# A change to a kernel

A Trainium2 kernel in raw Bass. Each change is traced through the code before it is run; then its result is given, and at the end why.

## The inputs

From the reference program:

~~~python
kernel_name = 'mk_decoder_preln_d1_seqx_r8_d09ab9'
~~~

The reference program's inputs, by name, type and shape:

~~~text
x: float32 [32, 64, 256]
ctx_512: float32 [32, 64, 64]
L0_attn_ln_q_g: float32 [256]
L0_attn_ln_q_b: float32 [256]
L0_attn_Wq: float32 [256, 256]
L0_attn_bq: float32 [256]
L0_attn_ln_kv_g: float32 [256]
L0_attn_ln_kv_b: float32 [256]
L0_attn_Wkv: float32 [256, 512]
L0_attn_bkv: float32 [512]
L0_attn_ln_h_g: float32 [16]
L0_attn_ln_h_b: float32 [16]
L0_attn_Wo: float32 [256, 256]
L0_attn_bo: float32 [256]
L0_xattn_Wq: float32 [2048, 256]
L0_xattn_w_kc_q: float32 [16, 128, 192]
L0_xattn_w_kc_kv: float32 [16, 128, 64]
L0_xattn_W_qr: float32 [16, 192, 64]
L0_xattn_W_kr: float32 [16, 64, 64]
L0_xattn_Wo: float32 [256, 2048]
L0_ffn_Wr: float32 [256, 8]
L0_ffn_Wg: float32 [8, 256, 256]
L0_ffn_Wu: float32 [8, 256, 256]
L0_ffn_Wd: float32 [8, 256, 256]
~~~

## The kernel

This version passes the check below. Parts that the changes do not touch are left out, as marked.

~~~python
from contextlib import ExitStack
import numpy as np
import concourse.bass as bass
from concourse import mybir
F32 = mybir.dt.float32
F32R = mybir.dt.float32r
I32 = mybir.dt.int32
U32 = mybir.dt.uint32
ALU = mybir.AluOpType
ACT = mybir.ActivationFunctionType
AX = mybir.AxisListType.X
EPS = 1e-5
B, S, D = 32, 64, 256
P = 128
NT = B * S // P
KD = D // P
H, HD = 16, 16
NP = H // 2
VW = 2 * HD + 2
XH, XK, XC, XQ = 16, 128, 64, 192
# ... lines 21 to 29 left out
def constants():
# ... lines 31 to 39 left out
    ang = ((p % S).astype(np.float32)[:, None] * f[None, :]).astype(np.float32).astype(np.float64)
# ... lines 41 to 44 left out
    a = np.repeat(angles(p % S, XC), 2, axis=1)
    c["kvc"] = np.cos(a)
    c["kvs"] = np.sin(a) * np.where(np.arange(XC) < XC // 2, -1.0, 1.0)
    a = np.repeat(angles(np.arange(S), XQ), 2, axis=1)
    t = np.zeros((P, 3, 4, S))
# ... lines 50 to 55 left out
    c["before"] = np.tile((i[None, :] < i[:, None]).astype(np.float64).reshape(1, -1), (P, 1))
# ... lines 57 to 63 left out
class Waits:
    def __init__(self, engine):
        self.engine, self.passed = engine, {}
    def wait_ge(self, sem, n):
        if n > self.passed.get(sem.name, 0):
            self.engine.wait_ge(sem, n)
            self.passed[sem.name] = n
class Space:
    def __init__(self, nc, start):
        self.nc, self.at = nc, start
# ... lines 74 to 110 left out
def decoder(nc, a, const_dram, const_at, out):
    with ExitStack() as ctx:
        ctx.enter_context(nc.allow_non_contiguous_dma(reason="small parameter vectors"))
        sem = lambda name: ctx.enter_context(nc.semaphore(name))
        banks = ctx.enter_context(nc.psum_tensor("bank", [P, 8 * 512], F32))
        bank = [banks[:, 512 * i:512 * i + 512] for i in range(8)]
# ... lines 117 to 128 left out
        ssb = [keep(f"ssb{i}", [P, 512]) for i in range(2)]
# ... lines 130 to 178 left out
        kvT = w2("kvT", [P, 8, XC])
# ... lines 180 to 193 left out
        before = s4("before", [P, 5, E])
# ... lines 195 to 213 left out
        row = s4("row", [1, sum(TILES)], I32)
        kept = Space(nc, s4.at)
        kvr = kept("kvr", [P, 8, XC])
# ... lines 217 to 219 left out
        qc = a2("qc", [P, NP, 512])
# ... lines 221 to 223 left out
        kvt = a2("kvt", [P, 8, XC])
# ... lines 225 to 235 left out
        wkv_s = s2("wkv_s", [P, XH, XC])
        woT = s2("woT", [P, 2, 4, D])
        whi = Space(nc, split_at)("whi", [P, E * WE], F32R)
        low = Space(nc, after_scores)
        wlo = low("wlo", [P, E * WE], F32R)
        wraw = Space(nc, after_scores)("wraw", [P, E * WE])
        s6 = Space(nc, keep.at + 4 * E * WE)
        xs = [s6(f"xs{i}", [P, D]) for i in range(4)]
        txh = [s6(f"txh{i}", [P, KD, P], F32R) for i in range(3)]
        txl = [s6(f"txl{i}", [P, KD, P], F32R) for i in range(3)]
        sg = [s6(f"sg{i}", [P, F]) for i in range(2)]
        gu = [s6(f"gu{i}", [P, F]) for i in range(2)]
        thh = [s6(f"thh{i}", [P, KF, P], F32R) for i in range(2)]
        thl = [s6(f"thl{i}", [P, KF, P], F32R) for i in range(2)]
        assert s6.at <= after_folds
        s7 = Space(nc, s4.at)
        ys = [s7(f"ys{i}", [P, D]) for i in range(4)]
        gb = [s7(f"gb{i}", [P, D]) for i in range(8)]
        assert s7.at <= after_scores
        slots = [nc.dram_tensor(f"slots{i}", (ROWS[i], D), F32, kind="Internal").ap() for i in range(2)]
        d_cst, d_x0, d_x1, d_w1, d_ln = sem("d_cst"), sem("d_x0"), sem("d_x1"), sem("d_w1"), sem("d_ln")
        d_brow, d_hcol, d_wo1, d_stage, d_keys, d_outs = sem("d_brow"), sem("d_hcol"), sem("d_wo1"), sem("d_stage"), sem("d_keys"), sem("d_outs")
        d_ctx, d_wr, d_out = sem("d_ctx"), sem("d_wr"), sem("d_out")
        d_wexp = [sem(f"d_wexp{i}") for i in range(E // 2)]
        d_fill, d_scat = sem("d_fill"), sem("d_scat")
        d_xs, d_ys, d_gb = ([sem(f"d_{n}{i}") for i in range(k)] for n, k in (("xs", 4), ("ys", 4), ("gb", 8)))
        s_phase = sem("phase")
        s_zero, s_ones = sem("vbd_zero"), sem("vbd_ones")
        s_bwide, s_w1, s_kcol, s_bias, s_crow, s_csplit = (
            sem("bwide_made"), sem("w1_split"), sem("kcol_made"), sem("bias_rows"), sem("crow_made"), sem("crow_split"))
        s_w1h, s_crh = sem("w1_high"), sem("crow_high")
        s_cvps, s_cvT, s_obps, s_borow = sem("value_bias_T"), sem("cvT_made"), sem("out_bias"), sem("borow_made")
        s_stat, s_mv, s_var, s_top, s_rstd, s_xhat = (
            sem("stat"), sem("mv"), sem("var"), sem("top"), sem("rstd"), sem("xhat"))
        s_xhatT, s_xth, s_xtl, s_hscale = sem("xhatT"), sem("xth"), sem("xtl"), sem("hscale_rows")
        s_qk, s_qkb, s_p01, s_p23, s_rot = sem("qk"), sem("qkb"), sem("p01"), sem("p23"), sem("rot")
        s_hsum, s_cent, s_sq, s_proj, s_val, s_hss, s_hvar = (
            sem("hsum"), sem("centred"), sem("sq"), sem("proj"), sem("values"), sem("hss"), sem("hvar"))
        s_newt, s_yn2, s_yn, s_ynT, s_keys = sem("newton"), sem("hscale"), sem("yn"), sem("ynT"), sem("keys")
        s_S, s_maxs, s_nmax, s_ex, s_exT, s_exs, s_av = (
            sem("S"), sem("maxs"), sem("nmax"), sem("ex"), sem("exT"), sem("exs"), sem("av"))
        s_rden, s_an, s_xb, s_anT, s_aT, s_po, s_resid = (
            sem("rden"), sem("an"), sem("xb"), sem("anT"), sem("aT"), sem("attn_out"), sem("resid"))
        s_kTp, s_kT, s_fps, s_fh, s_fold = (
# ... lines 280 to 287 stand in the diff
            sem("c_sum"), sem("c_inv"), sem("c_exn"), sem("c_ctxv"), sem("c_norm"), sem("c_out"), sem("c_x"))
        w_hi, w_lo = sem("w_high"), sem("w_low")
        r_route, r_rstd, r_xhat, r_xT, r_xTs, r_log, r_exp, r_pos, r_table = (
            sem("route"), sem("r_rstd"), sem("r_xhat"), sem("r_xT"), sem("r_xTs"), sem("r_logits"), sem("r_exp"), sem("r_pos"),
            sem("r_table"))
        r_tab = sem("r_tab")
        t_xT, t_xh, t_xl, t_proj, t_silu, t_gu, t_hT, t_hh, t_hl, t_down, t_y, t_comb = (
            sem("t_xT"), sem("t_xhigh"), sem("t_xlow"), sem("t_proj"), sem("t_silu"), sem("t_gu"), sem("t_hT"), sem("t_hhigh"),
            sem("t_hlow"), sem("t_down"), sem("t_y"), sem("t_comb"))
        def part_of(i):
            return int(i >= FIRST[1])
        RUNS = {i: range(i, min(i + 8, FIRST[q] + TILES[q])) for q in range(2) for i in range(FIRST[q], FIRST[q] + TILES[q], 8)}
        def load_run(e, table, run, most):
            return nc.values_load_multi_w_load_instructions(
                table[0:1, run[0]:run[-1] + 1], engines=[e.engine], min_val=0, max_val=most,
                skip_runtime_bounds_check_because="the table's rows and experts are bounded by the shapes")[1]
        RK = 24
        ROUTE_AT = {"stats": 6, "norm": 7, "T": 9, "logits": 10, "max": 10, "exp": 11, "rank": 11, "pos": 12, "slots": 13}
        AHEAD = 6
        ROUTE_LAST = {"stats": 0, "norm": 2, "T": 4, "logits": 6, "max": 6, "exp": 8, "rank": 9, "pos": 13, "slots": 14}
        RANK_PARTS = 4
        COMBINE_AT = TILES[0] + 5
        def mm(e, o, l, r, start, stop):
            return e.matmul(o, l, r, start=start, stop=stop, skip_group_check=True)
        def mm3(e, o, lh, ll, rh, rl, start, stop):
            mm(e, o, lh, rh, start, False)
            mm(e, o, lh, rl, False, False)
            return mm(e, o, ll, rh, False, stop)
        def transposes(e, pairs):
            for o, i in pairs:
                last = e.transpose(o, i, ident)
            return last
        tile = lambda t, n=1: x[:, t * D:(t + n) * D]
        x3 = x[:, :].rearrange("p (t d) -> p t d", d=D)
        half_cols = lambda c: slice(256 * (c % 2), 256 * (c % 2) + 256)
        ln_tiles = lambda g: slice((0, 2, 8)[g], (2, 8, NT)[g])
        ln_group = lambda c: 0 if c == 0 else 1 if c < 4 else 2
        cols = lambda c, t: slice(256 * (c % 2) + t * P, 256 * (c % 2) + (t + 1) * P)
        wide = lambda v: v[:, :].rearrange("p (h o) -> p h o", o=1).broadcast_to([P, 64, HD])
        qk_pair = qkb[:, :, :].rearrange("p t (h f two) -> p (t h) f two", f=8, two=2)
        qk_even, qk_odd = qk_pair[:, :, :, 0], qk_pair[:, :, :, 1]
        rot_c = C("rotc").rearrange("p (o f) -> p o f", o=1).broadcast_to([P, 64, 8])
        rot_s = C("rots").rearrange("p (o f) -> p o f", o=1).broadcast_to([P, 64, 8])
        pv = [q[:, :].rearrange("p (h f) -> p h f", f=8) for q in prod]
# ... lines 332 to 338 stand in the diff
        def rope_banks(blk, n):
            if blk == 0 and n == 1:
                return bank[4], bank[5]
            if blk == 0 and n < 3:
                return bank[1], bank[3]
            pair = 0 if blk and n < AHEAD else 2 * ((n + 1) % 2)
            return bank[pair], bank[pair + 1]
        def score_banks(b):
            return (bank[2], bank[3]) if b % 2 else (bank[4], bank[5])
        def score_segments(b):
            first = 2 if b % 2 else 4
            both = banks[:, 512 * first:512 * first + 1024].rearrange("p (o m) -> p o m", o=2)
            return both[:, :, 0:256].rearrange("p o (n l) -> p o n l", l=64)
        def latent_banks(blk, g):
            return rope_banks(blk, 10) if g == 3 else (bank[4], bank[5])
        per_head = lambda v: v[:, :].rearrange("p (n o) -> p n o", o=1).broadcast_to([P, 8, 64])
        segments = lambda b: b[:, :].rearrange("p (n l) -> p n l", l=64)
        two_halves = lambda b: b[:, :].rearrange("p (k n) -> p k n", k=KD)
        heads = lambda v: v.rearrange("p (n w) -> p n w", w=VW)
        def rope_cols(v, hp):
            four = v[:, :, 4 * HQ * (hp // 2):4 * HQ * (hp // 2 + 1)]
            return four.rearrange("p t (j r q) -> p t j r q", j=3, r=2)[:, :, :, hp % 2, :]
        ON_V = (7, 11)
        NV = len(ON_V)
        def on_v(n):
            return sum(q <= n for q in ON_V)
        def wait_rope(w, blk, n):
            if n in ON_V:
                w.wait_ge(c_ropeV, NV * blk + on_v(n))
            else:
                w.wait_ge(c_ropeG, (12 - NV) * blk + n + 1 - on_v(n))
        def wait_rope_free(w, blk, n):
            if n >= 0:
                wait_rope(w, blk, n)
            elif blk:
                wait_rope(w, blk - 1, n + 12)
        def tensor(e):
            w = Waits(e)
            def bank0_free(name, c):
                w.wait_ge(s_xtl, in_front("xT", name, c) + in_front("fnT", name, c))
                w.wait_ge(s_keys, in_front("yT0", name, c) + in_front("yT1", name, c))
                w.wait_ge(s_aT, in_front("anT", name, c))
            def bank1_free(name, c):
                w.wait_ge(s_qkb, 2 * in_front("qk0", name, c) - 1)
# ... lines 383 to 396 left out
            def half_products(blk, n):
# ... lines 398 to 401 left out
                else:
                    w.wait_ge(s_xtl, 10)
                    w.wait_ge(s_fold, 16)
                    w.wait_ge(s_ex, 31 if n == 0 else 32)
# ... lines 406 to 411 left out
                if blk and n < AHEAD:
                    w.wait_ge(c_rm0, 12 * blk + n)
                elif blk and n == AHEAD:
                    w.wait_ge(s_ex, 32 + 8 * blk)
                elif blk and n == AHEAD + 1:
                    w.wait_ge(c_rm, 12 * blk + AHEAD)
                    w.wait_ge(c_xc, 4 * blk)
                else:
                    w.wait_ge(c_rm, 12 * blk + n - 1 if n > 1 else 0)
                for half in range(2):
                    if half and blk and n < AHEAD:
                        w.wait_ge(c_rm, 12 * blk + n)
                    elif half and blk == 0 and n == 3:
                        w.wait_ge(c_rm0, 3)
# ... lines 426 to 429 left out
            def queries_keys(c, t):
# ... lines 431 to 440 left out
                mm(e, o[:, :], onesr[0:1, :], crh[0:1, :], False, False)
                mm(e, o[:, :], onesr[0:1, :], crl[0:1, :], False, True).then_inc(s_qk, 1)
# ... lines 443 to 455 left out
            def scores(c, pair):
# ... lines 457 to 460 left out
                w.wait_ge(s_ex, 4 * c + 2 * pair)
                for q in range(4):
                    tt, half = divmod(q, 2)
                    for b in range(2 * half, 2 * half + 2):
                        for j in (2 * pair, 2 * pair + 1):
                            r, at = slice(32 * j, 32 * j + 32), 64 * (b % 2)
                            last = mm(e, bank[3 + j % 2][at:at + 64, q * P:(q + 1) * P], qT[p2][r, tt, b * 64:(b + 1) * 64], kbd[p2][r, tt, b, :], True, True)
                last.then_inc(s_S, 1)
            def weights_T(c, u):
                n = 4 * c + u
                w.wait_ge(s_ex, n + 1)
                w.wait_ge(s_exs, n)
                transposes(e, [(bank[5][:, q * P:(q + 1) * P], ex[u][:, q * P:(q + 1) * P]) for q in range(4)]).then_inc(s_exT, 1)
            def values(c, u):
# ... lines 475 to 479 left out
                for q in range(4):
                    tt, half = divmod(q, 2)
                    for b in range(2 * half, 2 * half + 2):
                        at, h = 64 * (b % 2), tt * 4 + u
                        last = mm(e, bank[6 + half][at:at + 64, h * VW:(h + 1) * VW], ssb[u % 2][:, q * P + at:q * P + at + 64],
# ... lines 485 to 491 left out
            def attention_out(c):
# ... lines 493 to 495 left out
                for t in range(2):
                    for k in range(KD):
                        last = mm(e, bank[2][:, t * 256:(t + 1) * 256], aT[:, k, t * P:(t + 1) * P], wo1[:, k, :], k == 0, k == KD - 1)
                last.then_inc(s_po, 1)
            def bias_rows():
                w.wait_ge(s_bwide, 1)
                w.wait_ge(d_w1, 32)
                for k in range(KD):
                    mm(e, bank[4][:, 0:D], bwide[:, 0, k, :], w1[:, k, 0:D], k == 0, k == KD - 1)
                for k in range(KD):
                    last = mm(e, bank[5][:, :], bwide[:, 1, k, :], w1[:, k, D:3 * D], k == 0, k == KD - 1)
# ... lines 507 to 510 left out
            def output_bias():
                w.wait_ge(s_cvT, 1)
                w.wait_ge(d_wo1, 16)
                for k in range(KD):
                    last = mm(e, bank[7][:, 0:D], cvT[:, k, :], wo1[:, k, :], k == 0, k == KD - 1)
                last.then_inc(s_obps, 1)
            def keys_T(n):
                w.wait_ge(d_keys, 48)
                bank2_free("kT", n)
                if n < 8:
                    for h in range(4):
                        last = e.transpose(bank[2][0:XC, h * HQ:(h + 1) * HQ], wqr_s[:, (n // 2) * 4 + h, n % 2, :], ident[0:HQ, 0:HQ])
                else:
                    for h in range(8):
                        last = e.transpose(bank[2][0:XC, h * 64:(h + 1) * 64], wkr_s[:, 8 * (n - 8) + h, :], ident[0:XC, 0:XC])
                last.then_inc(s_kTp, 1)
            def keys_fold(n):
                w.wait_ge(s_kT, 10)
                bank2_free("wk", n)
                for g8 in range(8):
                    cols = slice(XC * g8, XC * (g8 + 1))
                    keys = lambda h: wkrT[:, 4 * (g8 // 2) + h, :]
                    if n < 2:
                        for r in range(2):
                            h = 2 * r + n
                            last = mm(e, bank[2][64 * r:64 * r + 64, cols], wqrT[:, g8, HQ * h + 32 * n:HQ * h + 32 * n + 64], keys(h), True, True)
                    else:
                        for h in range(4):
                            lo = HQ * h + 64 * (1 - h % 2)
                            last = mm(e, bank[2][32 * h:32 * h + 32, cols], wqrT[:, g8, lo:lo + 32], keys(h), True, True)
                last.then_inc(s_wkp, 1)
            def queries_fold(hp, k):
                w.wait_ge(d_stage, 32)
                if k == 0:
                    bank1_free("qf0", hp)
                else:
                    bank2_free("qf1", hp)
                for g in range(2):
                    last = mm(e, bank[1 + k][:, 0:2 * XQ].rearrange("p (t g q) -> p g t q", t=2, g=2)[:, g, :, :],
                              wq_s[:, 2 * hp + g, k * P:(k + 1) * P], wkc_s[:, 2 * hp + g, :].rearrange("p (t q) -> p t q", t=2), True, True)
                last.then_inc(s_fps, 1)
            def outputs_T(n):
                w.wait_ge(d_outs, 32)
                w.wait_ge(s_oT, n)
                transposes(e, [(bank[3][:, (h * 2 + t) * P:(h * 2 + t + 1) * P], wo_s[:, t, (2 * n + h) * P:(2 * n + h + 1) * P])
                               for h in range(2) for t in range(2)]).then_inc(s_oTp, 1)
            def outputs_fold(g):
                w.wait_ge(s_crow, 1)
                w.wait_ge(s_oT, 2 * g + 2)
# ... lines 560 to 567 stand in the diff
                bank0_free("fnT", c)
                transposes(e, [(bank[0][:, k * 256 + t * P:k * 256 + (t + 1) * P], xhat[:, 2 * c + t, k * P:(k + 1) * P])
                               for k in range(KD) for t in range(2)]).then_inc(s_xhatT, 1)
            for name, c in in_order(("bias_rows", "xT", "qk0", "qk1", "val", "cv_T", "out_bias", "yT0", "yT1", "S0", "S1", "T0", "T1", "T2", "T3",
                                     "V0", "V1", "V2", "V3", "anT", "wo", "kT", "wk", "oT", "wp", "qf0", "qf1", "fnT", "P")):
                if name == "xT":
                    norm_T(c)
                elif name in ("qk0", "qk1"):
                    queries_keys(c, int(name[2]))
                elif name == "val":
                    project_values(c)
                elif name in ("yT0", "yT1"):
                    heads_T(c, int(name[2]))
                elif name in ("S0", "S1"):
                    scores(c, int(name[1]))
                elif name in ("T0", "T1", "T2", "T3"):
                    weights_T(c, int(name[1]))
                elif name in ("V0", "V1", "V2", "V3"):
                    values(c, int(name[1]))
                elif name == "anT":
                    attended_T(c)
                elif name == "wo":
                    attention_out(c)
                elif name == "bias_rows":
                    bias_rows()
                elif name == "cv_T":
                    values_bias_T()
                elif name == "out_bias":
                    output_bias()
                elif name == "kT":
                    keys_T(c)
                elif name in ("qf0", "qf1"):
                    queries_fold(c, int(name[2]))
                elif name == "wk":
                    keys_fold(c)
                elif name == "oT":
                    outputs_T(c)
                elif name == "wp":
                    outputs_fold(c)
                elif name == "P":
                    half_products(0, c)
                elif name == "fnT":
                    first_norm_T(c)
            def latents(blk, g):
                w.wait_ge(s_wk, 3)
                if g < 3:
                    w.wait_ge(c_qb, 8 * blk + 2 * g)
                    w.wait_ge(c_xc, 4 * blk - 1 if blk else 0)
                else:
                    w.wait_ge(c_rm, 12 * blk + 11)
                rounds = [(0, 0), (0, 1), (1, 0), (1, 1)]
                if g == 3:
                    rounds = rounds[2:] + rounds[:2]
                for n, (j, half) in enumerate(rounds):
                    for tile_n in ((1,) if j else (0, 2)):
                        wait_rope(w, blk, 3 * g + tile_n)
                    for r in range(2):
                        for c in range(2):
                            rows = slice(64 * r, 64 * r + 64)
                            last = mm(e, latent_banks(blk, g)[r][64 * c:64 * c + 64, :], wqk[rows, 2 * j + c, g, half, :],
                                      rope[(3 * g + (1 if j else 2 * c)) % 6][half][rows, :], n == 0, n == 3)
                last.then_inc(c_lat, 2)
            def context_T(blk):
                w.wait_ge(c_kvr, blk + 1)
                w.wait_ge(s_an, 8)
                w.wait_ge(s_exs, 32 + 8 * blk)
                for b in range(8):
                    for c in range(2):
                        last = mm(e, bank[6][64 * c:64 * c + 64, b * XC:(b + 1) * XC], kvr[0:64, b, :], ident[0:64, 0:64], True, True)
                last.then_inc(c_kvTp, 1)
            def cross_scores(blk, b):
                i = 8 * blk + b
                w.wait_ge(c_qb, 8 * blk + 6)
                w.wait_ge(c_kvT, blk + 1)
                w.wait_ge(s_ex, 32 + i - 1)
                for n2 in range(4):
                    if n2 == 3 or b:
                        w.wait_ge(c_qb, 8 * (blk + 1))
                    for odd in range(2):
                        rows = slice(64 * odd, 64 * odd + 64)
                        for c in range(2):
                            last = mm(e, score_banks(b)[odd][64 * c:64 * c + 64, 64 * n2:64 * n2 + 64], qc[rows, 2 * n2 + c, b * 64:(b + 1) * 64],
                                      kvT[rows, b, :], True, True)
                last.then_inc(s_S, 1)
            def cross_weights_T(blk, b):
                i = 8 * blk + b
                w.wait_ge(c_exn, i + 1)
                w.wait_ge(s_exs, 32 + i)
# ... lines 656 to 670 stand in the diff
                w.wait_ge(r_xTs, blk)
                w.wait_ge(s_xtl, 10 + 2 * blk + k)
# ... lines 673 to 686 stand in the diff
                    last.then_inc(c_co, 1)
            def route_T(b):
                w.wait_ge(r_xhat, b + 1)
                w.wait_ge(c_cn, 8 * (b + 1))
                w.wait_ge(s_exs, 32 + 8 * (b + 1))
                w.wait_ge(c_kvT, min(b + 2, 4))
                w.wait_ge(r_route, RK * b)
                for k in range(KD):
                    last = transposes(e, [(bank[6 + k][:, t * P:(t + 1) * P], mxhat[:, t, k * P:(k + 1) * P]) for t in range(4)])
                last.then_inc(r_xT, 1)
            def route_logits(b):
                w.wait_ge(r_xTs, b + 1)
                w.wait_ge(d_wr, 16)
                for t in range(4):
                    for k in range(KD):
                        last = mm(e, bank[7][:, t * E:(t + 1) * E], mxT[:, k, t * P:(t + 1) * P], wr[:, k, :], k == 0, k == KD - 1)
                last.then_inc(r_log, 1)
            def route_pos(b):
                w.wait_ge(r_route, RK * b + 17)
                if b < 3:
                    w.wait_ge(c_rm, min(12 * (b + 2) + AHEAD, 48))
                mm(e, pos_bank(b)[:, 32:64], C("tri"), chosen[:, :, :].rearrange("p t n -> p (t n)"), True, False)
                last = mm(e, pos_bank(b)[:, 32:64], C("ones"), before[:, 0:4, :].rearrange("p t n -> p (t n)"), False, True)
                if b >= 2:
                    last = mm(e, pos_bank(b)[:, 64:64 + E], C("ones"), before[:, 4, :], True, True)
                last.then_inc(r_pos, 1)
            def route_step(b, n, at=ROUTE_AT):
                if n == at["T"]:
                    route_T(b)
                elif n == at["logits"]:
                    route_logits(b)
                elif n == at["pos"]:
                    route_pos(b)
            for blk in range(4):
                for n in rope_tiles(blk):
                    if blk or n > 2:
                        half_products(blk, n)
                    if blk and n == AHEAD:
                        for part in range(2):
                            cross_out(blk - 1, 3, part)
                    if n == 7:
                        context_T(blk)
                    if blk:
                        route_step(blk - 1, n)
                    if n >= 10 and blk < 3:
                        norm_T(blk, n - 10)
                    if n in LAT_AT[blk]:
                        latents(blk, LAT_AT[blk][n])
                latents(blk, 3)
# ... lines 736 to 746 stand in the diff
                    if s < AHEAD - 1 and blk < 3:
                        half_products(blk + 1, s + 1)
                    if s >= 6:
                        cross_out(blk, OUT_AT[s - s % 2], s % 2)
            def x_T(i):
                w.wait_ge(d_xs[i % 4], 16 * (i // 4 + 1))
                w.wait_ge(c_xc, 13)
                w.wait_ge(t_xl, i)
                transposes(e, [(bank[0][:, k * P:(k + 1) * P], xs[i % 4][:, k * P:(k + 1) * P]) for k in range(KD)]).then_inc(t_xT, 1)
# ... lines 756 to 762 stand in the diff
                    last = mm3(e, bank[1 + i % 2][:, :], txh[i % 3][:, k, :], txl[i % 3][:, k, :], whi[:, cols], wlo[:, cols], k == 0, k == KD - 1)
                last.then_inc(t_proj, 1)
            def h_T(i):
                w.wait_ge(t_gu, i + 1)
                w.wait_ge(t_hl, i)
                w.wait_ge(c_xc, 16)
                transposes(e, [(bank[3][:, k * P:(k + 1) * P], gu[i % 2][:, k * P:(k + 1) * P]) for k in range(KF)]).then_inc(t_hT, 1)
            def down(i, at):
                w.wait_ge(t_hl, i + 1)
                w.wait_ge(t_y, i - 1)
                for k in range(KF):
                    cols = bass.ds(at + 2 * F * KD + D * k, D)
                    last = mm3(e, bank[4 + i % 2][:, 0:D], thh[i % 2][:, k, :], thl[i % 2][:, k, :], whi[:, cols], wlo[:, cols], k == 0, k == KF - 1)
                last.then_inc(t_down, 1)
            tiles = sum(TILES)
            at = {}
            x_T(0)
            for part in range(2):
                cross_out(3, 3, part)
            x_T(1)
            for i in range(tiles + 2):
                if i < tiles:
                    w.wait_ge(r_table, part_of(i) + 1)
                    if i in RUNS:
                        at.update(zip(RUNS[i], load_run(e, eoff, RUNS[i], (E - 1) * WE)))
                    gate_up(i, at[i])
                if 1 <= i <= tiles:
                    h_T(i - 1)
                if i >= 2:
                    down(i - 2, at[i - 2])
                if i + 2 < tiles:
                    x_T(i + 2)
                route_step(3, i, ROUTE_LAST)
            e.drain().then_inc(s_phase, 1)
        def vector(e):
            w = Waits(e)
            def norm_stats(g):
                at = ln_tiles(g)
                if g == 0:
                    w.wait_ge(d_x0, 16)
                else:
                    w.wait_ge(d_x1, 32)
                for t in range(at.start, at.stop):
# ... lines 806 to 882 left out
            def scores_max(c, u):
# ... lines 884 to 888 left out
                w.wait_ge(s_ex, n - 1)
# ... lines 890 to 969 left out
            def rope_products(blk, n):
# ... lines 971 to 974 left out
                for m, half, q in ((0, 0, 0), (3, 0, 3), (1, 1, 1), (2, 1, 2)):
                    w.wait_ge(c_proj, 24 * blk + 2 * n + 1 + half)
                    last = e.tensor_tensor(
                        m4[n % 2][m][:, :].rearrange("p (b s) -> p b s", s=S), products[half][:, :].rearrange("p (b s) -> p b s", s=S),
                        table[:, j, q, :].rearrange("p (o s) -> p o s", o=1).broadcast_to([P, 8, S]), ALU.mult)
                    if m == 3:
                        last.then_inc(c_rm0, 1)
                last.then_inc(c_rm, 1)
                if n in ON_V:
                    w.wait_ge(c_rm, 12 * blk + n + 1)
# ... lines 985 to 1034 left out
            def route_stats(b):
                w.wait_ge(c_xc, 4 * (b + 1))
# ... lines 1037 to 1040 left out
                w.wait_ge(r_route, RK * b + 1)
# ... lines 1042 to 1044 left out
                w.wait_ge(r_route, RK * b + 2)
# ... lines 1046 to 1053 left out
            def route_max(b):
# ... lines 1055 to 1057 left out
                w.wait_ge(r_route, RK * b + 4)
                e.tensor_tensor(ew[:, :, :], l3, per_tile(emax), ALU.subtract).then_inc(r_route, 1)
            def rank_compare(b):
# ... lines 1061 to 1063 left out
                at = RK * b
# ... lines 1065 to 1069 left out
            def rank_sum(b):
                at = RK * b
# ... lines 1072 to 1075 left out
            def rank_chosen(b):
                at = RK * b
# ... lines 1078 to 1093 left out
            def rank_shares(b):
                at = RK * b
# ... lines 1096 to 1102 left out
            def route_slots(b):
                at = RK * b
# ... lines 1105 to 1116 left out
            def route_count(b):
                w.wait_ge(r_route, RK * b + 23)
# ... lines 1119 to 1123 left out
            def table_ends(q):
                n, cap, at = TILES[q], CAP[q], 10 * q
                w.wait_ge(r_route, RK * PARTS_OF[q][1])
# ... lines 1127 to 1136 left out
            def table_rows(q):
                n, at = TILES[q], 10 * q
                mine = slice(FIRST[q], FIRST[q] + n)
# ... lines 1140 to 1168 left out
                    rank_shares(b)
                elif n == at["slots"]:
                    route_slots(b)
                    if b == 3:
                        return
                    if b < 2:
                        e.drain().then_inc(r_route, 1)
                    else:
                        route_count(b)
            def norm_stats(blk):
                nxt = blk + 1
                for t in range(4):
                    last = e.bn_stats(stat[:, t, :], tile(4 * nxt + t))
                last.then_inc(s_stat, 1)
                w.wait_ge(s_stat, 4 + blk + 1)
                for t in range(4):
                    last = e.bn_aggr(mv[:, t, :], stat[:, t, :])
                last.then_inc(s_mv, 1)
                w.wait_ge(s_mv, 4 + blk + 1)
                w.wait_ge(s_rstd, 4 + blk)
                e.tensor_scalar(small[:, 0:4], mv[:, 0:4, 1], EPS, None, ALU.add).then_inc(s_top, 1)
            def norm_vectors(blk):
                nxt = blk + 1
                w.wait_ge(s_rstd, 4 + blk + 1)
                w.wait_ge(s_xhatT, 10 + 2 * blk)
                for t in range(4):
                    last = e.tensor_scalar(xhat[:, t, :], tile(4 * nxt + t), mv[:, t, 0:1], rstd[:, t:t + 1], ALU.subtract, ALU.mult)
                last.then_inc(s_xhat, 1)
            def cross_max(blk, b):
                i = 8 * blk + b
                w.wait_ge(s_S, 16 + i + 1)
                w.wait_ge(s_nmax, 32 + i - 1)
                e.tensor_reduce(qmax[b % 2][:, :].rearrange("p (o n) -> p o n", o=2), score_segments(b), AX, ALU.max).then_inc(s_maxs, 1)
                w.wait_ge(s_maxs, 32 + i + 1)
                w.wait_ge(s_ex, 32 + i - 1)
                e.tensor_scalar(nmax[b % 2][:, :], qmax[b % 2][:, :], -1.0, None, ALU.mult).then_inc(s_nmax, 1)
            def cross_sum(blk, b):
                i = 8 * blk + b
                w.wait_ge(s_ex, 32 + i + 1)
                w.wait_ge(c_inv, i - 1)
                e.tensor_reduce(csum[b % 2][:, :], segments(ex[b % 4]), AX, ALU.add).then_inc(c_sum, 1)
                w.wait_ge(c_sum, i + 1)
                w.wait_ge(c_exn, i - 1)
                e.reciprocal(inv[b % 2][:, :], csum[b % 2][:, :]).then_inc(c_inv, 1)
# ... lines 1213 to 1219 stand in the diff
            def cross_out(blk, t):
                w.wait_ge(c_co, 4 * blk + t + 1)
                e.tensor_tensor(tile(4 * blk + t), out_bank(blk, t)[:, 0:D], tile(4 * blk + t), ALU.add).then_inc(c_xc, 1)
            def weights_low(n):
                at = slice(WE * n, WE * (n + 1))
                w.wait_ge(w_hi, n + 1)
                e.tensor_tensor(wlo[:, at], wraw[:, at], whi[:, at].bitcast(F32), ALU.subtract).then_inc(w_lo, 1)
            for blk in range(4):
                for n in rope_tiles(blk):
                    if blk or n > 2:
                        rope_products(blk, n)
                    if blk and n == AHEAD:
                        cross_out(blk - 1, 3)
                    if n == 7 and blk < 3:
                        norm_stats(blk)
                    if n == 8 and blk < 3:
                        norm_vectors(blk)
                    if n == 11 and blk < 3:
                        norm_T(blk, 1)
                    if blk:
                        route_step(blk - 1, n)
                    if n == 10 and blk < 3:
                        norm_T(blk, 0)
                    if blk == 3 and n in (9, 10):
                        weights_low(n - 9)
                for s in range(13):
                    if s < AHEAD and blk < 3:
                        rope_products(blk + 1, s)
                    if s < 8:
                        cross_max(blk, s)
                    if 1 <= s < 9:
                        cross_sum(blk, s - 1)
                    if 4 <= s < 12:
                        context_out(blk, s - 4)
                    if s - 2 in OUT_AT:
                        cross_out(blk, OUT_AT[s - 2])
                    if s == (6, 2)[blk == 3] and blk:
                        route_step(blk - 1, 13)
                    if blk == 3 and s == 8:
                        table(0)
                    if blk == 3 and 9 <= s < 13:
                        weights_low(s - 7)
            def x_low(i):
# ... lines 1263 to 1303 left out
        def scalar(e):
# ... lines 1305 to 1323 left out
            def values_diag(c):
# ... lines 1325 to 1327 left out
                for half in range(2):
                    r = slice(64 * half, 64 * half + 64)
                    for h2 in range(2):
                        to = vbd[c % 2][64 * h2:64 * h2 + 64, :, :].rearrange("p (t b) w -> p t b w", b=2)[:, :, half, :]
                        last = e.activation(
                            to.rearrange("p t (n w) -> p t n w", w=VW)[:, :, :, HD * h2:HD * h2 + HD],
                            bank[1][r, :].rearrange("p (t n h d) -> p t n h d", t=2, n=NP, h=2)[:, :, :, h2, :], ACT.Copy)
                last.then_inc(s_val, 1)
            def copy_heads(c, t):
# ... lines 1337 to 1343 left out
                for h2 in range(2):
                    last = e.activation(
                        kbd[p2][:, :, 2 * t:2 * t + 2, 64 * h2:64 * h2 + 64], bank[0][:, 256:512].rearrange("p (t b l) -> p t b l", t=2, b=2),
                        ACT.Identity, bias=kcol[:, h2, 1:2], scale=kcol[:, h2, 0:1])
                last.then_inc(s_keys, 1)
            def exponential(c, u):
# ... lines 1350 to 1355 left out
                last.then_inc(s_ex, 1)
            def copy_weights(c, u):
# ... lines 1358 to 1360 left out
                e.activation(ssb[u % 2][:, :], bank[5][:, :], ACT.Copy).then_inc(s_exs, 1)
# ... lines 1362 to 1399 left out
            def outputs_T(n):
                w.wait_ge(s_oTp, n + 1)
                w.wait_ge(s_wpp, n // 2 - 1)
                e.activation(woT[:, n // 2 % 2, 2 * (n % 2):2 * (n % 2) + 2, :], bank[3][:, :].rearrange("p (h n) -> p h n", h=2), ACT.Copy).then_inc(s_oT, 1)
# ... lines 1404 to 1438 left out
            def latents(blk, g):
                w.wait_ge(c_lat, 8 * blk + 2 * g + 2)
                w.wait_ge(c_co, 4 * blk)
                for pair in range(2):
                    e.activation(qc[:, 2 * g + pair, :], latent_banks(blk, g)[pair][:, :], ACT.Copy).then_inc(c_qb, 1)
            def context_T(blk):
                w.wait_ge(c_kvTp, blk + 1)
                w.wait_ge(s_S, 16 + 8 * blk)
                e.activation(kvT[:, :, :], bank[6][:, :].rearrange("p (b c) -> p b c", c=XC), ACT.Copy).then_inc(c_kvT, 1)
            def cross_exp(blk, b):
# ... lines 1449 to 1451 left out
                for odd in range(2):
                    for n in range(4):
                        last = e.activation(ex[b % 4][:, (2 * n + odd) * 64:(2 * n + odd + 1) * 64], score_banks(b)[odd][:, n * 64:(n + 1) * 64], ACT.Exp,
                                            bias=nmax[b % 2][:, 4 * odd + n:4 * odd + n + 1], scale=1.0)
                last.then_inc(s_ex, 1)
            def cross_weights_T(blk, b):
                i = 8 * blk + b
                w.wait_ge(s_exT, 32 + i + 1)
                w.wait_ge(c_ctxv, i - 1)
                e.activation(ssb[b % 2][:, :], bank[6][:, :], ACT.Copy).then_inc(s_exs, 1)
# ... lines 1462 to 1465 left out
            def weights_high(n):
                at = slice(WE * n, WE * (n + 1))
# ... lines 1468 to 1471 left out
            def route_step(b, n, at=ROUTE_AT):
# ... lines 1473 to 1478 left out
                elif n == at["exp"]:
                    w.wait_ge(r_route, RK * b + 5)
# ... lines 1481 to 1533 left out
        def gpsimd(e):
# ... lines 1535 to 1562 left out
            def context(blk):
# ... lines 1564 to 1566 left out
                w.wait_ge(c_ctxv, 8 * blk)
                e.tensor_tensor(kvr[:, :, :], ctxs[:, :, :], spread_over("kvc", 0, XC), ALU.mult).then_inc(c_kvc, 1)
                w.wait_ge(c_kvr, blk)
                e.tensor_tensor(kvt[:, :, 0:hc], ctxs[:, :, hc:XC], spread_over("kvs", 0, hc), ALU.mult)
                e.tensor_tensor(kvt[:, :, hc:XC], ctxs[:, :, 0:hc], spread_over("kvs", hc, XC), ALU.mult).then_inc(c_kvt, 1)
                w.wait_ge(c_kvc, blk + 1)
                w.wait_ge(c_kvt, blk + 1)
                e.tensor_tensor(kvr[:, :, :], kvr[:, :, :], kvt[:, :, :], ALU.add).then_inc(c_kvr, 1)
            def rope_sums(blk, n):
# ... lines 1576 to 1578 left out
                w.wait_ge(c_rm, 12 * blk + n + 1)
# ... lines 1580 to 1583 left out
            def route_step(b, n, at=ROUTE_AT):
                if n == at["stats"]:
                    w.wait_ge(r_route, RK * b + 3)
                    w.wait_ge(r_xhat, b)
                    e.tensor_tensor(mrstd[:, :], mvar[:, :], C("power")[:, 0:4], ALU.pow).then_inc(r_rstd, 1)
            def scatter(b, n):
                q = int(b == 3)
                t, k = divmod(n, 2)
                w.wait_ge(r_route, RK * b + 23)
# ... lines 1593 to 1600 left out
            for blk in range(4):
# ... lines 1602 to 1611 left out
                for s in range(13):
                    if 1 <= s < 9:
                        cross_normed(blk, s - 1)
                    if s < AHEAD and blk < 3:
# ... lines 1616 to 1639 left out
        def sync(e):
# ... lines 1641 to 1648 left out
            e.dma_start(wkv_s[:, :, :], a["L0_xattn_w_kc_kv"].rearrange("h k d -> k h d")).then_inc(d_outs, 16)
# ... lines 1650 to 1666 left out
            def context_load(blk):
                w.wait_ge(c_kvt, blk)
# ... lines 1669 to 1680 left out
            w.wait_ge(c_kvr, 4)
# ... lines 1682 to 1732 left out
def kernel(**inputs):
# ... lines 1734 to 1742 left out
    parts, at, n = [], {}, 0
    for name, c in constants().items():
        at[name] = (n, n + c.shape[1])
        n += c.shape[1]
        parts.append(c)
    at["_"] = n
    const = give("constants", np.ascontiguousarray(np.concatenate(parts, axis=1)))
    out = nc.dram_tensor("out", (B, S, D), F32, kind="ExternalOutput").ap()
    decoder(nc, aps, const, at, out)
    return run_bass_kernel_spmd(nc, [arrays], core_ids=[0]).results[0]["out"]
~~~

## The check

Each version is built for the chip and then run in the instruction-level simulator with its race detector on. The run must end, and the outputs must be finite and agree with the reference within bounds. A version can fail by a data race, a semaphore race, a deadlock, NaN or inf, wrong values, a read of memory that it has not written, or a refusal by the build. The simulator fills memory that was never written with NaN and refuses most reads of bytes that still belong to an earlier tile.

## Change 1, to the kernel above

~~~diff
--- before.py
+++ after.py
@@ -280,8 +280,8 @@
             sem("keysT_ps"), sem("keysT"), sem("fold_ps"), sem("fold_high"), sem("fold_low"))
         s_oTp, s_oT, s_wpp, s_wp, s_wkp, s_wk = (
             sem("outsT_ps"), sem("outsT"), sem("out_fold_ps"), sem("out_fold"), sem("key_fold_ps"), sem("key_fold"))
-        c_kvc, c_kvt, c_kvr, c_kvTp, c_kvT, c_rm0 = (
-            sem("kv_c"), sem("kvt"), sem("kvr"), sem("kvT_ps"), sem("kvT"), sem("rope_first"))
+        c_kvc, c_kvt, c_kvr, c_kvTp, c_kvT, c_rm0, c_ctx0 = (
+            sem("kv_c"), sem("kvt"), sem("kvr"), sem("kvT_ps"), sem("kvT"), sem("rope_first"), sem("context_part"))
         c_proj, c_rm, c_ropeG, c_ropeV, c_lat, c_qb = (
             sem("c_proj"), sem("c_rm"), sem("c_ropeG"), sem("c_ropeV"), sem("c_lat"), sem("c_qb"))
         c_sum, c_inv, c_exn, c_ctxv, c_cn, c_co, c_xc = (
@@ -332,7 +332,8 @@
         yr_pair = [y[:, :, :].rearrange("p t (h f two) -> p (t h) f two", f=8, two=2) for y in yr]
         yr_head = [y[:, :, :].rearrange("p t (h d) -> p (t h) d", d=HD) for y in yr]
         rope_tiles = lambda blk: range(AHEAD if blk else 0, 12)
-        out_bank = lambda blk, t: bank[(0, 1, 4, 5 if blk == 3 else 0)[t]]
+        out_bank = lambda blk, t: bank[(0, 4, 5, 3)[t] if blk == 3 else (0, 4, 0, 0)[t]]
+        context_banks = lambda b: (bank[7], bank[1] if b > 2 else bank[7])
         OUT_AT = {6: 0, 8: 1, 10: 2}
         pos_bank = lambda b: bank[1] if b < 3 else bank[7]
         LAT_AT = [{4: 0, 7: 1, 11: 2}] + [{6: 0, 8: 1, 11: 2}] * 3
@@ -560,8 +561,8 @@
                 w.wait_ge(s_wp, g)
                 for q in range(2):
                     for h2 in range(2):
-                        h = 2 * q + h2
-                        last = mm(e, bank[4][64 * h2:64 * h2 + 64, q * D:(q + 1) * D], wkv_s[:, 4 * g + h, :], woT[:, g % 2, h, :], True, True)
+                        h, at = 2 * q + h2, 64 * (h2 ^ (g > 1))
+                        last = mm(e, bank[4][at:at + 64, q * D:(q + 1) * D], wkv_s[:, 4 * g + h, :], woT[:, g % 2, h, :], True, True)
                 last.then_inc(s_wpp, 1)
             def first_norm_T(c):
                 w.wait_ge(s_xhat, 9)
@@ -656,15 +657,22 @@
                 w.wait_ge(c_kvT, blk + 1)
                 w.wait_ge(s_xtl, 10 + 2 * min(blk + 1, 3))
                 transposes(e, [(bank[6][:, q * P:(q + 1) * P], ex[b % 4][:, q * P:(q + 1) * P]) for q in range(4)]).then_inc(s_exT, 1)
-            def contexts(blk, b):
+            def contexts(blk, b, parts=(0, 1)):
                 i = 8 * blk + b
                 w.wait_ge(s_exs, 32 + i + 1)
                 w.wait_ge(c_cn, i)
                 w.wait_ge(r_route, RK * (blk - 1) + 5 if blk else 0)
-                for odd in range(2):
-                    rows = slice(64 * odd, 64 * odd + 64)
-                    last = mm(e, bank[7][rows, :], kvr[rows, b, :], ssb[b % 2][rows, :], True, True)
-                last.then_inc(c_ctxv, 1)
+                if b > 2:
+                    w.wait_ge(c_rm, 12 * (blk + 1) + AHEAD if blk < 3 else 48)
+                    w.wait_ge(r_route, RK * blk)
+                if parts == (1,):
+                    w.wait_ge(c_ctx0, 3 * blk + b + 1)
+                for part in parts:
+                    for odd in range(2):
+                        rows, at = slice(64 * odd, 64 * odd + 64), 64 * (odd ^ part)
+                        last = mm(e, context_banks(b)[part][at:at + 64, 256 * part:256 * part + 256], kvr[rows, b, :],
+                                  ssb[b % 2][rows, 256 * part:256 * part + 256], True, True)
+                last.then_inc(c_ctxv if 1 in parts else c_ctx0, 1)
             def norm_T(blk, k):
                 w.wait_ge(s_xhat, 9 + blk + 1)
                 w.wait_ge(c_kvT, blk + 1)
@@ -673,14 +681,13 @@
                 transposes(e, [(bank[6][:, t * P:(t + 1) * P], xhat[:, t, k * P:(k + 1) * P]) for t in range(4)]).then_inc(s_xhatT, 1)
             def cross_out(blk, t, part):
                 w.wait_ge(c_cn, 8 * blk + 2 * t + 2)
-                w.wait_ge(s_ex, 32 + 8 * blk + 7 if t == 2 else 32)
-                w.wait_ge(r_route, RK * blk if t else 0)
-                if blk < 3:
-                    w.wait_ge(c_rm, 12 * (blk + 1) + AHEAD)
-                    w.wait_ge(c_xc, 4 * blk + 1 if t == 3 else 0)
-                else:
-                    w.wait_ge(c_rm, 48)
-                    w.wait_ge(s_ex, 64 if t == 3 else 32)
+                w.wait_ge(c_rm, 12 * (blk + 1) + AHEAD if blk < 3 else 48)
+                if t == 1 or (blk == 3 and t == 2):
+                    w.wait_ge(s_ex, 32 + 8 * blk + 7)
+                elif blk == 3 and t == 3:
+                    w.wait_ge(s_ex, 64)
+                elif t > 1:
+                    w.wait_ge(c_xc, 4 * blk + (1, 3)[t - 2])
                 for n in range(4 * NP // 8 * part, 4 * NP // 8 * (part + 1)):
                     last = mm(e, out_bank(blk, t)[:, 0:D], qc[:, n, t * P:(t + 1) * P], wop[:, n, :], n == 0, n == NP - 1)
                 if part:
@@ -736,11 +743,15 @@
                 if blk < 3:
                     half_products(blk + 1, 0)
                 for s in range(12):
+                    if 4 <= s < 7:
+                        contexts(blk, s - 4, (0,))
                     if 3 <= s < 11:
                         cross_weights_T(blk, s - 3)
                     if s < 8:
                         cross_scores(blk, s)
-                    if s >= 4:
+                    if 4 <= s < 7:
+                        contexts(blk, s - 4, (1,))
+                    elif s >= 7:
                         contexts(blk, s - 4)
                     if s == (5, 1)[blk == 3] and blk:
                         route_step(blk - 1, 12)
@@ -756,7 +767,7 @@
             def gate_up(i, at):
                 w.wait_ge(t_xl, i + 1)
                 w.wait_ge(t_gu, i - 1)
-                w.wait_ge(c_xc, min(14 + i, 15))
+                w.wait_ge(c_cn, 32)
                 w.wait_ge(w_lo, E)
                 for k in range(KD):
                     cols = bass.ds(at + 2 * F * k, 2 * F)
@@ -1213,7 +1224,13 @@
             def context_out(blk, b):
                 i = 8 * blk + b
                 w.wait_ge(c_ctxv, i + 1)
-                e.tensor_copy(qc[:, :, b * 64:(b + 1) * 64], bank[7][:, :].rearrange("p (n s) -> p n s", s=S)).then_inc(c_cn, 1)
+                if b > 2:
+                    for part in range(2):
+                        last = e.tensor_copy(qc[:, 4 * part:4 * part + 4, b * 64:(b + 1) * 64],
+                                             context_banks(b)[part][:, 256 * part:256 * part + 256].rearrange("p (n s) -> p n s", s=S))
+                    last.then_inc(c_cn, 1)
+                else:
+                    e.tensor_copy(qc[:, :, b * 64:(b + 1) * 64], bank[7][:, :].rearrange("p (n s) -> p n s", s=S)).then_inc(c_cn, 1)
             def norm_T(blk, k):
                 w.wait_ge(s_xth, 10 + 2 * blk + k + 1)
                 e.tensor_tensor(xtls[(blk + 1) % 2][:, k, :], bank[6][:, :], xths[(blk + 1) % 2][:, k, :].bitcast(F32), ALU.subtract).then_inc(s_xtl, 1)
~~~

### Trace

1. Hunks in order.
 - Adds semaphore `c_ctx0`.
 - `out_bank`: (0,4,0,0) for blk<3, (0,4,5,3) for blk 3. New `context_banks`: bank 7, and bank 1 for part 1 when b>2.
 - `outputs_fold`: halves swapped for g>1 in bank 4.
 - `contexts`: two parts, with crossed partitions in part 1.
 - `cross_out`: waits rewritten.
 - Tensor loop: part 0 of b=0..2 is issued before `cross_weights_T`.
 - `gate_up`: `c_xc` wait becomes `c_cn` 32.
 - `context_out`: two copies when b>2.

2. Do the numbers survive the swap? `cross_scores` puts head pair n=2*n2+c on ex partitions 64*c, columns (2*n2+odd)*64. After the transpose, ssb rows are 64*odd and columns are 64*n+s. Part 1 (columns 256..511) is therefore n=4..7, and its output lands at 64*(odd^1). `outputs_fold(g)` makes n=2g+q, so g>1 is n=4..7, placed at 64*(h2^1). Both operands of `qc[:, n, ...]` by `wop[:, n, :]` swap the same halves, and a sum over partitions does not notice. The evacuation of bank 4 into `wop` is left out.

3. Row tiles in one bank. Old code: rows 0-63 to partitions 0-63, rows 64-127 to 64-127, disjoint quadrants. New, b<=2: part 0 odd=1 (row tile 64) and part 1 odd=0 (row tile 0) both write bank 7 partitions 64-127. The Trainium skill's PSUM page says different row tiles of one tiling mode in one bank × quadrant collide. Between them stands `w.wait_ge(c_ctx0, 3 * blk + b + 1)`. Part-0 calls at s=4,5,6 give 3 increments a block: targets are 1,2,3 in block 0, 4,5,6 in block 1, and 10,11,12 in block 3. The increment rides on the last matmul, and matmuls complete in program order (tensor engine page), so both part-0 matmuls are finished. For b>2, part 1 goes to bank 1, so the same quadrant is in another bank; within each part the two row tiles write different quadrants.

4. Does start=True in part 1 harm part 0? It clears bits of bank 7, not data, and part 0 never accumulates. `context_out` waits `c_ctxv` i+1, posted only when 1 is in `parts`, on the last matmul; that covers part 0 too. The next b waits `c_cn` i before rewriting bank 7. `ssb` reuse waits `c_ctxv` i-1, still after both parts.

5. Bank 1 before `contexts(blk,3)` (tensor s=7). Earlier users:
 - `half_products(blk+1, 0..5)`, the last issued at s=4. The read ends at `c_rm` 12(blk+1)+6, which is waited. Block 3: tile 11 uses banks 0,1 and `c_rm` 48 is waited.
 - `route_pos(blk-1)`, at s=5 (s=1 in block 3), in `pos_bank` = bank 1. Its vector reads end with the 24th increment, either `e.drain()` or `route_count`; the wait is `r_route` RK*blk: 24, 48, 72.
 Might `table(0)` read bank 1 later? The earlier version's `cross_out(3,1,0)` wrote bank 1 at tensor s=8 after only `c_cn` 28 (vector s=7) and r_route 72. It was unordered with `table(0)` at vector s=8 and passed, so no bank-1 read is there.

6. Bank 1 afterwards. Next block: n=6 uses banks 2,3; then `cross_out(blk,3)` waits `c_cn` 8blk+8, which is all the context copies. Only then does n=7 write banks 0,1. After block 3, `gate_up(0)` takes bank 1 with `w.wait_ge(c_cn, 32)`. `gate_up(1)` takes bank 2, last read by exp of b=7; `cross_out(3,3)`, earlier on tensor, waited s_ex 64.

7. `cross_out` banks, blk<3.
 - t=0, bank 0, s=6,7: `c_rm` 12(blk+1)+6 closes the rope reads.
 - t=1, bank 4, s=8,9: even scores end at b=6; s_ex 32+8blk+7 is exactly b=6 done, and its max read precedes through nmax.
 - t=2, bank 0, s=10: c_xc 4blk+1, t=0 read.
 - t=3, bank 0: c_xc 4blk+3, t=2 read.
 `latents(blk+1,0)` in banks 4,5 waits c_xc 4(blk+1)-1, covering t=1. n=7 in bank 0 waits c_xc 4(blk+1), covering t=3. No other matmul starts in bank 0 or 4 between the two accumulating parts.

8. Block 3. Bank 4 and bank 5 wait s_ex 63; bank 3 waits s_ex 64 (b=7 uses 2,3). Followers: `x_T(0)` bank 0 waits c_xc 13; `h_T` bank 3 waits c_xc 16; `down` in banks 4,5 follows `h_T(0)` on tensor and so inherits c_xc 16. The removed 14/15 waits of `gate_up` guarded old out banks 1 and 4 only; bank 1 is handled in step 6.

9. Could the earlier waits lock up? `contexts(blk,b,(0,))` at s=4+b needs `c_cn` 8blk+b, for b>0 from vector s=b+3, whose inputs include `contexts(blk,b-1)` part 1, scores b+3 and, for blk<3, rope tile b+3, all issued by tensor s<=b+3. `contexts(blk,3)` at s=7 needs `c_rm` from vector s=5 (tile 5, tensor s=4) and r_route RK*blk from vector s=6, after `context_out(2)` fed by tensor s=6 and `cross_max(6)` fed by tensor s=6. t=2 at s=10 needs vector s=8, which needs contexts(4) from tensor s=8. t=3 needs vector s=12, which needs nothing past s=11. Parts of route slots are left out; the printed waits form no cycle.

10. Bank 7 at the earlier part 0. In block 1, `route_logits(0)` used bank 7; `r_route` RK*(blk-1)+5 is still waited in the part-0 call. In block 0 the only printed bank-7 uses are older prologue ones, and `context_T` has already waited s_an 8 ahead of it. `s_exs` 32+i+1 was produced by the preceding `cross_weights_T`; nothing is read before it exists.

11. Legality. `qc[:, 4*part:4*part+4, 64 cols]` is [P,4,64], and the bank slice of 256 rearranges to [4,64]: equal shapes, one PSUM input. Matmuls start at partitions 0 or 64 with 64 columns of output partitions and 256 free. The printed semaphores are about 143 plus E/2, against the 256 on the core, of which some are reserved. `context_part` is a fresh name in `Waits`.

12. Two copies on vector with one increment on the last: vector is FIFO, and the tensor reader waits `c_cn`. The first copy touches bank 7, the second bank 1; neither bank has a scalar reader at that time in the printed code.

13. Weighing: no fault was found. The riskiest access is the crossed part-1 write to bank 7 partitions 64-127, closed by the `c_ctx0` wait; next is bank 1 at b=3, closed by `c_rm` and `r_route`. The remaining doubt lies in omitted route and scalar lines. The forecast is that it passes.

Verdict before the run: it passes the check (chance of passing: 88 in 100).

### Result

The version passed the check. It also gave the right result on a Trainium2 chip.

## Why change 1 passed

A near version failed with a data race:

~~~text
PsumBankConflict: PSUM bank conflict (core 0): PE WRITE(bank) and the earlier PE WRITE(bank) both use PSUM bank 7, partitions 64-95, and nothing orders them: the earlier instruction is PE instruction #1594 and engine PE is only synchronized with PE instructions through #1564. PSUM collision: two Tensor Engine matmuls from different row tiles (stationary operands at SBUF partitions 64 and 0, tiling mode 64x64) write the same PSUM bank quadrant (partitions 64-127 and 64-127) without ordering. The PE array runs different row tiles of one tiling mode concurrently; on trn2 this is NRT error 1004 (PSUM_COLLISION) at 4 or more fp32 columns per matmul and silently wrong sums at 1-2 columns.
[cut]
~~~

From that version to this one:

~~~diff
--- before.py
+++ after.py
@@ -281,6 +281,6 @@
         s_oTp, s_oT, s_wpp, s_wp, s_wkp, s_wk = (
             sem("outsT_ps"), sem("outsT"), sem("out_fold_ps"), sem("out_fold"), sem("key_fold_ps"), sem("key_fold"))
-        c_kvc, c_kvt, c_kvr, c_kvTp, c_kvT, c_rm0 = (
-            sem("kv_c"), sem("kvt"), sem("kvr"), sem("kvT_ps"), sem("kvT"), sem("rope_first"))
+        c_kvc, c_kvt, c_kvr, c_kvTp, c_kvT, c_rm0, c_ctx0 = (
+            sem("kv_c"), sem("kvt"), sem("kvr"), sem("kvT_ps"), sem("kvT"), sem("rope_first"), sem("context_part"))
         c_proj, c_rm, c_ropeG, c_ropeV, c_lat, c_qb = (
             sem("c_proj"), sem("c_rm"), sem("c_ropeG"), sem("c_ropeV"), sem("c_lat"), sem("c_qb"))
@@ -666,4 +666,6 @@
                     w.wait_ge(c_rm, 12 * (blk + 1) + AHEAD if blk < 3 else 48)
                     w.wait_ge(r_route, RK * blk)
+                if parts == (1,):
+                    w.wait_ge(c_ctx0, 3 * blk + b + 1)
                 for part in parts:
                     for odd in range(2):
@@ -671,6 +673,5 @@
                         last = mm(e, context_banks(b)[part][at:at + 64, 256 * part:256 * part + 256], kvr[rows, b, :],
                                   ssb[b % 2][rows, 256 * part:256 * part + 256], True, True)
-                if 1 in parts:
-                    last.then_inc(c_ctxv, 1)
+                last.then_inc(c_ctxv if 1 in parts else c_ctx0, 1)
             def norm_T(blk, k):
                 w.wait_ge(s_xhat, 9 + blk + 1)
~~~

The weakest place is bank 7 for b = 0 to 2. Part 0 with `odd` = 1 uses rows 64-127 and writes partitions 64-127. Part 1 with `odd` = 0 uses rows 0-63 and, through `64 * (odd ^ part)`, writes partitions 64-127 as well. The other two matmuls meet on partitions 0-63 in the same way.

The rule comes from the message and from the Trainium skill's PSUM page: two row tiles of one tiling mode may not write one bank and quadrant concurrently, and queue order on the Tensor engine does not order them. Their columns are disjoint, but the rule goes by bank and quadrant.

What keeps it right is `last.then_inc(c_ctxv if 1 in parts else c_ctx0, 1)` on part 0, with `w.wait_ge(c_ctx0, 3 * blk + b + 1)` before part 1. The near version lacks exactly this semaphore, this increment and this wait. Its message names two PE writes in bank 7, row tiles 64 and 0, partitions 64-127, with PE synchronized only through #1564 while the earlier write is #1594. The transposes and scores issued between the parts therefore did not count as order.

For b > 2 part 1 goes to bank 1, so no such pair arises.

The trace in hindsight. The forecast was right. Step 3 decided it: it found the row-tile pair in bank 7 and closed it with the `c_ctx0` wait, whose targets recount to 1,2,3, then 4,5,6, and 10,11,12 in block 3.

Step 9 stops short at "t=2 at s=10 needs vector s=8". For blk < 3 that is what the `c_xc` wait needs, but the wait `c_cn` 8blk+6, present in every block, needs `context_out(blk, 5)` at vector s=9, fed by tensor s=9; it still precedes s=10, so no cycle follows.

Step 5 inferred from the earlier pass that the left-out `table(0)` reads nothing in bank 1. Step 2 rested on the left-out copy of bank 4 into `wop`, and step 9 on left-out route lines. The correct values, in the check and on the chip, settle the swapped halves; the finished runs settle the deadlock doubt.

To carry over. When a change splits matmuls into parts or moves their output partitions, list the stationary row start and the output bank and quadrant of each; two different row starts of one tiling mode on one bank and quadrant need a wait or an explicit drain between them, even on the same engine and with disjoint columns.
